# A change to a kernel

A Trainium2 kernel in raw Bass for eight cores. Each change is traced through the code before it is run; then its result is given, and at the end why.

## The inputs

From the reference program:

~~~python
kernel_name = 'mk_sandwich_d1_jaxref_1024_4b3356'
def setup_inputs(seed: int = 0):
    np.random.seed(seed)
    _w = jnp.asarray
    def _L0_attn_setup():
        import jax, jax.numpy as jnp
        import numpy as np
        B, S, D = (4, 2048, 1024)
        key = jax.random.key(seed)
        ks = jax.random.split(key, 7)
        s = 1.0 / np.sqrt(D)
        return {'x': jax.random.normal(ks[0], (B, S, D), dtype=jnp.float32), 'Wq': jax.random.normal(ks[1], (D, D), dtype=jnp.float32) * s, 'bq': jnp.zeros((D,), dtype=jnp.float32), 'Wk': jax.random.normal(ks[2], (D, D), dtype=jnp.float32) * s, 'bk': jnp.zeros((D,), dtype=jnp.float32), 'Wv': jax.random.normal(ks[3], (D, D), dtype=jnp.float32) * s, 'bv': jnp.zeros((D,), dtype=jnp.float32)}
    _L0_attn_in = _L0_attn_setup()
    def _L0_ffn_setup():
        import jax, jax.numpy as jnp
        import numpy as np
        from jax import lax
        DIM = 1024
        N_EXPERTS = 16
        TOPK = 4
        N_GROUPS = 4
        TOPK_GROUPS = 2
        ROUTE_SCALE = 1.0
        INTER = 512
        SHARED_INTER = 2 * INTER
        def _gate(x, gate_w):
            T = x.shape[0]
            logits = x @ gate_w.T
            scores = jax.nn.softmax(logits.astype(jnp.float32), axis=-1)
            original_scores = scores
            g = scores.reshape(T, N_GROUPS, N_EXPERTS // N_GROUPS)
            group_scores = g.max(axis=-1)
            _, gidx = lax.top_k(group_scores, TOPK_GROUPS)
            gmask = jnp.zeros_like(group_scores).at[jnp.arange(T)[:, None], gidx].set(1.0)
            masked = (g * gmask[..., None]).reshape(T, N_EXPERTS)
            _, indices = lax.top_k(masked, TOPK)
            weights = jnp.take_along_axis(original_scores, indices, axis=1)
            weights = weights * ROUTE_SCALE
            return (weights.astype(x.dtype), indices)
        key = jax.random.key(seed)
        ks = jax.random.split(key, 8)
        s = lambda fan_in: 1.0 / np.sqrt(fan_in)
        return {'x': jax.random.normal(ks[0], (2, 1024, DIM), dtype=jnp.float32), 'gate_w': jax.random.normal(ks[1], (N_EXPERTS, DIM), dtype=jnp.float32) * s(DIM), 'w1': jax.random.normal(ks[2], (N_EXPERTS, DIM, INTER), dtype=jnp.float32) * s(DIM), 'w2': jax.random.normal(ks[3], (N_EXPERTS, INTER, DIM), dtype=jnp.float32) * s(INTER), 'w3': jax.random.normal(ks[4], (N_EXPERTS, DIM, INTER), dtype=jnp.float32) * s(DIM), 'ws1': jax.random.normal(ks[5], (DIM, SHARED_INTER), dtype=jnp.float32) * s(DIM), 'ws2': jax.random.normal(ks[6], (SHARED_INTER, DIM), dtype=jnp.float32) * s(SHARED_INTER), 'ws3': jax.random.normal(ks[7], (DIM, SHARED_INTER), dtype=jnp.float32) * s(DIM)}
    _L0_ffn_in = _L0_ffn_setup()
    _d = {
        "L0_attn_x": _L0_attn_in["x"],
        "L0_attn_Wq": _L0_attn_in["Wq"],
        "L0_attn_bq": _L0_attn_in["bq"],
        "L0_attn_Wk": _L0_attn_in["Wk"],
        "L0_attn_bk": _L0_attn_in["bk"],
        "L0_attn_Wv": _L0_attn_in["Wv"],
        "L0_attn_bv": _L0_attn_in["bv"],
        "L0_ffn_gate_w": _L0_ffn_in["gate_w"],
        "L0_ffn_w1": _L0_ffn_in["w1"],
        "L0_ffn_w2": _L0_ffn_in["w2"],
        "L0_ffn_w3": _L0_ffn_in["w3"],
        "L0_ffn_ws1": _L0_ffn_in["ws1"],
        "L0_ffn_ws2": _L0_ffn_in["ws2"],
        "L0_ffn_ws3": _L0_ffn_in["ws3"],
    }
    _x0 = _d["L0_attn_x"]
    _d["L0_attn_x"] = jax.random.normal(jax.random.fold_in(jax.random.key(seed), 1), (16, 2048, 1024), dtype=_x0.dtype)
    del _x0
    return _d
~~~

## The kernel

This version passes the check below. Parts that the changes do not touch are left out, as marked.

~~~python
import numpy as np
import contextlib
import concourse.bass as bass
import concourse.mybir as mybir
from concourse.bass_utils import run_bass_kernel_spmd
F32 = mybir.dt.float32
BF16 = mybir.dt.bfloat16
I32 = mybir.dt.int32
U32 = mybir.dt.uint32
AF = mybir.ActivationFunctionType
ALU = mybir.AluOpType
AX = mybir.AxisListType
P = 128
D = 1024
DS = D // P
INTER = 512
NEXP = 16
TOPK = 4
EPS = 1e-5
NCORES = 8
NB = 2
S = 2048
TT = S // P
NT = NB * TT
NTOK = NB * S
CH = 512
NCH = S // CH
ISQ = 1.0 / 32.0
FAR = 4096
RT = (NTOK * TOPK - 256) // 256 + NEXP
NI = 2 * RT
NBLK = NTOK // 256
NA = 4
UNITS = [("A", k) for k in range(NA)] + [("R", i) for i in range(RT)] + [("B", k) for k in range(NA, NBLK)]
NU = len(UNITS)
FIRST_B = NA + RT
HALVES = [1 if kind == "R" else 2 for kind, _ in UNITS]
H0 = [sum(HALVES[:n]) for n in range(NU)]
PAIRS = []
# ... lines 40 to 44 left out
COMB = [2 * blk + q for _, blk, _ in PAIRS for q in range(2)]
def roots_at(p):
    turn, _, kind = PAIRS[p]
    return (turn, 2) if kind == "B" else (turn + 1, 1)
def norm_at(p):
    return roots_at(p + 1) if p + 1 < len(PAIRS) else (NU, 3)
class Chain:
    def __init__(self, eng, sem):
        self.eng = eng
        self.sem = sem
        self.n = 0
    def after(self, instruction):
        instruction.then_inc(self.sem, 1)
        self.n += 1
        self.eng.wait_ge(self.sem, self.n)
def y_bank(n, q, dh):
    c = 4 * n + 2 * q + dh
    return 5 + c % 2 if n < NA else 4 + c % 3
def y_before(n, q, dh):
    for c in range(4 * n + 2 * q + dh - 1, -1, -1):
        m, r = divmod(c, 4)
        if y_bank(m, r // 2, r % 2) == y_bank(n, q, dh):
            return m, r // 2, r % 2
    return None
def build():
    nc = bass.Bass("TRN2", target_bir_lowering=False, dynamic_dma_scratch_size=8192)
    x_in = nc.dram_tensor("x", [NTOK, D], F32, kind="ExternalInput").ap()
    Wq = nc.dram_tensor("Wq", [D, D], F32, kind="ExternalInput").ap()
    Wk = nc.dram_tensor("Wk", [D, D], F32, kind="ExternalInput").ap()
    Wv = nc.dram_tensor("Wv", [D, D], F32, kind="ExternalInput").ap()
    bqd = nc.dram_tensor("bq", [DS, P], F32, kind="ExternalInput").ap()
    bkd = nc.dram_tensor("bk", [DS, P], F32, kind="ExternalInput").ap()
    bvd = nc.dram_tensor("bv", [1, D], F32, kind="ExternalInput").ap()
    gate_w = nc.dram_tensor("gate_w", [NEXP, D], F32, kind="ExternalInput").ap()
    w1 = nc.dram_tensor("w1", [NEXP, D, INTER], F32, kind="ExternalInput").ap()
    w2 = nc.dram_tensor("w2", [NEXP, INTER, D], F32, kind="ExternalInput").ap()
    w3 = nc.dram_tensor("w3", [NEXP, D, INTER], F32, kind="ExternalInput").ap()
    ws1 = nc.dram_tensor("ws1", [D, 2 * INTER], F32, kind="ExternalInput").ap()
    ws2 = nc.dram_tensor("ws2", [2 * INTER, D], F32, kind="ExternalInput").ap()
    ws3 = nc.dram_tensor("ws3", [D, 2 * INTER], F32, kind="ExternalInput").ap()
    out_t = nc.dram_tensor("out", [NTOK, D], F32, kind="ExternalOutput").ap()
    x1d = nc.dram_tensor("x1d", [NTOK, D], F32, kind="Internal").ap()
    xn2d = nc.dram_tensor("xn2d", [NTOK, D], BF16, kind="Internal").ap()
    zd = nc.dram_tensor("zd", [NA * 256, D], F32, kind="Internal").ap()
    yd = nc.dram_tensor("yd", [RT * 256, D], F32, kind="Internal").ap()
    wb1 = nc.dram_tensor("wb1", [NEXP * P, 4096], BF16, kind="Internal").ap()
    wb3 = nc.dram_tensor("wb3", [NEXP * P, 4096], BF16, kind="Internal").ap()
    wb2 = nc.dram_tensor("wb2", [NEXP * P, 4096], BF16, kind="Internal").ap()
    with contextlib.ExitStack() as ctx:
        ent = ctx.enter_context
        def sb(name, cols, dt):
            return ent(nc.sbuf_tensor(name, [P, cols], dt))
        identb = sb("identb", P, BF16)
# ... lines 98 to 100 left out
        bq3 = sb("bq3", 24, BF16)
# ... lines 102 to 111 left out
        EK = sb("EK", NT * TOPK, F32)
        bvr = sb("bvr", D, F32)
        urep = sb("urep", D, BF16)
        XNB = sb("XNB", 2048, BF16)
        XS = sb("XS", 2048, F32)
        RA = sb("RA", 16384, F32)
        RV = sb("RV", 16384, BF16)
        RG = sb("RG", 8192, F32)
        RX = sb("RX", 16384, BF16)
        RM = sb("RM", 8192, BF16)
        RT_ = sb("RT", 8192, BF16)
        PS = ent(nc.psum_tensor("PS", [P, 4096], F32))
        def sem(name):
            return ent(nc.semaphore(name))
        def ring(name, n):
            return [sem(f"{name}{i}") for i in range(n)]
        d_small, d_wv, d_wq, d_wk = sem("d_small"), sem("d_wv"), sem("d_wq"), sem("d_wk")
# ... lines 129 to 133 left out
        t_setup, t_wvT, t_T, t_V, t_u, t_b, t_M, t_G = [sem("t_" + n) for n in ("setup", "wvT", "T", "V", "u", "b", "M", "G")]
        t_sc, t_av, t_gt, t_gm = [sem("t_" + n) for n in ("sc", "av", "gt", "gm")]
        t_x, t_h1, t_h3, t_y, t_p1, t_tot, t_oh = [sem("t_" + n) for n in ("x", "h1", "h3", "y", "p1", "tot", "oh")]
        v_own, v_bq, v_bG, v_st1, v_n1, v_r, v_V = [sem("v_" + n) for n in ("own", "bq", "bG", "st1", "n1", "r", "V")]
# ... lines 138 to 140 left out
        s_setup, s_wvT, s_sd1, s_xnT, s_u, s_M, s_G, s_exp = [sem("s_" + n) for n in ("setup", "wvT", "sd1", "xnT", "u", "M", "G", "exp")]
# ... lines 142 to 147 left out
        Wv_b, Wq_b, Wk_b = RAb[:, 0:8192], RAb[:, 8192:16384], RAb[:, 16384:24576]
        XS0 = RA[:, 12288:16384]
        Ab = RAb
        xnT, GT, V, M, WvT = RX, RGb, RV, RM, RT_
# ... lines 152 to 212 left out
        Y = [RA[:, 10240 + i * 1024:10240 + (i + 1) * 1024] for i in range(4)]
        Xg = [RT_[:, i * 2048:(i + 1) * 2048] for i in range(3)]
        XT = [XS[:].bitcast(BF16)[:, i * 2048:(i + 1) * 2048] for i in range(2)]
# ... lines 216 to 218 left out
        def bank(i, w=1):
            return PS[:, i * 512:(i + w) * 512]
        def bankb(i):
            return PS[:, i * 512:(i + 1) * 512].bitcast(BF16)
        def rows(t, i, n=P):
            return t[i * n:(i + 1) * n, :]
        def blocks(ap, a):
            return ap.rearrange("p (a t) -> p a t", a=a)
        def col(ap, i):
            return ap[:, i:i + 1]
        def mean(s):
            return lnm[:, 4 * s:4 * s + 1]
        def var(s):
            return lnm[:, 4 * s + 1:4 * s + 2]
        def rstd(s):
            return lnm[:, 4 * s + 2:4 * s + 3]
        def mrstd(s):
            return lnm[:, 4 * s + 3:4 * s + 4]
        def xnb(gti):
            if gti < TT:
                return xnb0[:, gti * D:(gti + 1) * D]
            return XNB[:, (gti % 2) * D:(gti % 2 + 1) * D]
        def xs(gti):
            if gti < TT:
                return XS0[:, (gti % 4) * D:(gti % 4 + 1) * D]
            return XS[:, (gti % 2) * D:(gti % 2 + 1) * D]
        def xs_landed(eng, gti):
            if gti < TT:
                eng.wait_ge(d_x0[gti % 4], 16 * (gti // 4 + 1))
            else:
                eng.wait_ge(d_x1[gti % 2], 16 * ((gti - TT) // 2 + 1))
        def y_evicted(eng, n, q, dh):
            kind, i = UNITS[n]
            if kind == "A":
                eng.wait_ge(s_y, 4 * n + 2 * q + dh + 1)
            elif kind == "R" and dh == 0:
                eng.wait_ge(s_y, 4 * NA + 2 * i + q + 1)
            elif kind == "R":
                eng.wait_ge(v_y, 2 * i + q + 1)
            else:
                eng.wait_ge(v_z, 4 * (n - FIRST_B) + 2 * q + dh + 1)
        def xg_landed(eng, n):
            routed = UNITS[n][0] == "R"
            turns = [m for m in range(n % 3, n + 1, 3) if (UNITS[m][0] == "R") == routed]
            eng.wait_ge((d_xg if routed else d_xs)[n % 3], 32 * len(turns))
        def all_stored(eng):
            for i in range(4):
                eng.wait_ge(d_y[i], 16 * len([m for m in range(2 * FIRST_B) if m % 4 == i]))
        @block.sync
        def _(q):
# ... lines 269 to 280 left out
            def load_residual(i):
                q.dma_start(out=xr[i % 4], in_=rows(x_in, i)).then_inc(d_xr[i % 4], 16)
            def store_xn2(i):
                q.wait_ge(g_xb, i + 1)
                q.dma_start(out=rows(xn2d, i), in_=xn2b[i % 2]).then_inc(d_xns[i % 2], 16)
            for b in range(NB):
# ... lines 287 to 289 left out
                for kb in range(TT):
# ... lines 291 to 302 left out
                    if b == 1 and kb == 3:
                        q.wait_ge(t_V, NT)
                        for k in range(2):
                            q.wait_ge(d_xns[k], 16 * (TT // 2))
# ... lines 307 to 311 left out
            def load_rows(n):
                q.wait_ge(t_x, 2 * (n - 3) + 2)
                for k in range(2):
                    q.wait_ge(d_xns[k], 16 * (NT // 2))
                for h in range(2):
                    q.dma_start(out=Xg[n % 3][:, h * D:(h + 1) * D],
                                in_=rows(xn2d, 2 * UNITS[n][1] + h)).then_inc(d_xs[n % 3], 16)
            def store_y(n):
                kind, i = UNITS[n]
                for h in range(2):
                    m = 2 * n + h
                    if kind == "A":
                        q.wait_ge(s_y, 4 * n + 2 * h + 2)
                        dst = rows(zd, 2 * i + h)
                    else:
                        q.wait_ge(s_y, 4 * NA + 2 * i + h + 1)
                        q.wait_ge(v_y, 2 * i + h + 1)
                        dst = rows(yd, 2 * i + h)
                    q.dma_start(out=dst, in_=Y[m % 4]).then_inc(d_y[m % 4], 16)
            for n in range(FIRST_B):
                if 3 <= n + 2 < NA or n + 2 >= FIRST_B:
# ... lines 333 to 336 left out
            def finish(pair):
                for h in range(2):
                    c = 2 * pair + h
                    q.wait_ge(g_o, c + 1)
                    q.dma_start(out=rows(out_t, COMB[c]), in_=x1l[c % 4]).then_inc(d_out[c % 4], 16)
# ... lines 342 to 353 left out
                        if c >= 4:
                            q.wait_ge(g_o, c - 3)
                        q.dma_start(out=acc[c % 4], in_=rows(zd, COMB[c])).then_inc(d_z[c % 4], 16)
                if pair >= 1:
                    finish(pair - 1)
            finish(len(PAIRS) - 1)
            for i in range(4):
                q.wait_ge(d_out[i], 16 * NT // 4)
        @block.gpsimd
        def _(g):
            own = Chain(g, g_own)
            last_w, last_x, last_y = g.to_reg(NEXP * P - 1), g.to_reg(NTOK - 1), g.to_reg(RT * 256 - 1)
            for h in range(2):
                g.dma_start(out=blocks(Wv_b, DS)[:, 4 * h:4 * h + 4, :],
                            in_=Wv[512 * h:512 * h + 512, :].rearrange("(a p) d -> p a d", p=P)).then_inc(d_wv, 16)
            g.memset(identb[:], 0.0)
            g.memset(identf[:], 0.0)
            g.memset(epsc[:], EPS)
            own.after(g.iota(smx[:, 0:16].bitcast(I32), pattern=[[1, 16]], base=0, channel_multiplier=0))
            own.after(g.tensor_copy(iota16[:], smx[:, 0:16].bitcast(I32)))
            own.after(g.iota(smx[:, 0:1].bitcast(I32), pattern=[[1, 1]], base=0, channel_multiplier=1))
            g.tensor_copy(pcol[:], smx[:, 0:1].bitcast(I32))
            g.affine_select(out=identb[:], in_=identb[:], compare_op=ALU.not_equal,
                            fill=1.0, base=0, pattern=[[-1, P]], channel_multiplier=1)
            g.affine_select(out=identf[:], in_=identf[:], compare_op=ALU.not_equal,
                            fill=1.0, base=0, pattern=[[-1, P]], channel_multiplier=1).then_inc(g_const, 1)
            for W, dst, landed in ((Wq, Wq_b, d_wq), (Wk, Wk_b, d_wk)):
                for h in range(2):
                    g.dma_start(out=blocks(dst, DS)[:, 4 * h:4 * h + 4, :],
                                in_=W[512 * h:512 * h + 512, :].rearrange("(a p) d -> p a d", p=P)).then_inc(landed, 16)
            def convert(k):
                e, piece = divmod(k, 3)
                if k >= 4:
                    g.wait_ge(d_cast[k % 4], 16 * (k // 4))
                src, dst, na = ((w1, wb1, 8), (w3, wb3, 8), (w2, wb2, 4))[piece]
                g.dma_start(out=rows(dst, e).rearrange("p (a i) -> p a i", a=na),
                            in_=src[e].rearrange("(a p) i -> p a i", p=P)).then_inc(d_cast[k % 4], 16)
            turns = iter(range(3 * NEXP))
            def convert_next(ready, value):
                g.wait_ge(ready, value)
                convert(next(turns))
            for j in (1, 6, 11):
                convert_next(t_M, j)
            for b in range(NB):
                if b == 1:
                    for j in (1, 4, 7, 10, 13):
                        convert_next(t_V, TT + j)
                for j in (1, 6, 11, 16, 21, 26):
                    convert_next(t_G, b * NCH * DS + j)
                for j in (1, 2, 4, 5, 7, 8, 10, 11, 13, 14, 15):
                    convert_next(t_sc, b * TT + j)
                if b == 1:
                    g.wait_ge(v_n1, NT)
                    g.memset(Lt, 1.0)
                    g.memset(onesb, 1.0)
# ... lines 409 to 413 left out
                    g.wait_ge(t_G, 2 * NCH * DS)
                    for W, dst, na in ((ws1, SW1, 8), (ws3, SW3, 8), (ws2, SW2, 8)):
                        for h in range(2):
                            g.dma_start(out=blocks(dst[:, 0:8192], na)[:, 4 * h:4 * h + 4, :],
                                        in_=W[512 * h:512 * h + 512, :].rearrange("(a p) d -> p a d", p=P)
                                        ).then_inc(d_sw, 16)
                for kb in range(TT):
# ... lines 421 to 424 left out
                    g.tensor_copy(xn2b[kb % 2], tb[kb % 2]).then_inc(g_xb, 1)
                    if b == 0 and kb in (1, 4, 7, 10, 13, 15):
                        convert(next(turns))
            assert next(turns, None) is None
            def load_w(dst, src, i, landed):
                g.indirect_dma_start(out=dst, out_offset=None, in_=src,
                                     in_offset=bass.IndirectOffsetOnAxis(ap=col(widx, i), axis=0),
                                     bounds_check=last_w, oob_is_err=False).then_inc(landed, 16)
            def gather_x(n):
                i = UNITS[n][1]
                g.wait_ge(t_x, 2 * (n - 3) + 2)
                for h in range(2):
                    g.indirect_dma_start(out=Xg[n % 3][:, h * D:(h + 1) * D], out_offset=None, in_=xn2d,
                                         in_offset=bass.IndirectOffsetOnAxis(ap=col(lidx, 2 * i + h), axis=0),
                                         bounds_check=last_x, oob_is_err=False).then_inc(d_xg[n % 3], 16)
# ... lines 440 to 466 left out
            def gather_y(c):
                if c >= 2:
                    g.wait_ge(v_c, c - 1)
                for k in range(TOPK):
                    g.indirect_dma_start(out=yg[c % 2][:, k * D:(k + 1) * D], out_offset=None, in_=yd,
                                         in_offset=bass.IndirectOffsetOnAxis(ap=col(posi, 4 * COMB[c] + k), axis=0),
                                         bounds_check=last_y, oob_is_err=False).then_inc(d_yg[c % 2], 16)
            def add_x1(c):
                g.wait_ge(s_nrm, c + 1)
                g.wait_ge(d_x1l[c % 4], 16 * (c // 4 + 1))
                g.tensor_tensor(out=x1l[c % 4], in0=acc[c % 4], in1=x1l[c % 4], op=ALU.add).then_inc(g_o, 1)
# ... lines 478 to 483 left out
            for c in range(NT - 4, NT):
                add_x1(c)
        @block.tensor
        def _(t):
            t.wait_ge(d_small, 64)
            t.wait_ge(g_const, 1)
            t.transpose(bank(7)[:, 0:8], RA[0:DS, 12288:12288 + P], identf[0:DS, 0:DS])
            t.transpose(bank(7)[:, 8:16], RA[0:DS, 13312:13312 + P], identf[0:DS, 0:DS])
            for j in range(DS):
                ins = t.transpose(bank(7)[:, 16 + j * 16:32 + j * 16], RA[0:NEXP, 14336 + j * P:14336 + (j + 1) * P],
                                  identf[0:NEXP, 0:NEXP])
            ins.then_inc(t_setup, 1)
            t.wait_ge(d_wv, 32)
            for dt in range(DS):
                if dt == 0:
                    t.wait_ge(s_setup, 1)
                if dt >= 2:
                    t.wait_ge(s_wvT, dt - 1)
                for a in range(DS):
                    ins = t.transpose(bankb(6 + dt % 2)[:, a * P:(a + 1) * P],
                                      Wv_b[:, a * D + dt * P:a * D + (dt + 1) * P], identb[:])
                ins.then_inc(t_wvT, 1)
            def rows_T(gti):
                t.wait_ge(v_n1, gti + 1)
                if gti < TT:
                    if gti < 2:
                        t.wait_ge(s_wvT, 7 + gti)
                    else:
                        t.wait_ge(s_xnT, gti - 1)
                else:
                    t.wait_ge(s_xnT, gti)
                pb = 6 + gti % 2 if gti < TT else 7
                for a in range(DS):
                    ins = t.transpose(bankb(pb)[:, a * P:(a + 1) * P], xnb(gti)[:, a * P:(a + 1) * P], identb[:])
                ins.then_inc(t_T, 1)
            def values(gti):
                tile = gti % TT
                t.wait_ge(s_xnT, gti + 1)
                if gti == 0:
                    t.wait_ge(s_wvT, DS)
                if gti >= 2:
                    t.wait_ge(v_V, gti - 1)
                if tile < 2 and gti >= TT:
                    t.wait_ge(v_x1, gti - 1)
                for eh in range(2):
                    for dt in range(DS):
                        ins = t.matmul(bank(2 * (gti % 2) + eh), xnT[:, dt * S + tile * P:dt * S + (tile + 1) * P],
                                       WvT[:, dt * D + eh * 512:dt * D + (eh + 1) * 512],
                                       start=(dt == 0), stop=(dt == DS - 1))
                ins.then_inc(t_V, 1)
            def project(b):
                for cc in range(NCH):
                    for j in range(DS):
                        k = (b * NCH + cc) * DS + j
                        if k >= 2:
                            t.wait_ge(s_G, k - 1)
                        if k < 2:
                            t.wait_ge(s_M, 16)
                            t.wait_ge(s_xnT, TT)
                        if b == 1 and cc == 0 and j < 2:
                            t.wait_ge(s_xfT, TT)
                        for dt in range(DS):
                            ins = t.matmul(bank(4 + k % 2), M[:, dt * D + j * P:dt * D + (j + 1) * P],
                                           xnT[:, dt * S + cc * CH:dt * S + (cc + 1) * CH],
                                           start=(dt == 0), stop=(dt == DS - 1))
                        ins.then_inc(t_G, 1)
            def scores(b):
                for qb in range(TT):
                    i = b * TT + qb
                    if qb == 0:
                        t.wait_ge(s_G, (b + 1) * NCH * DS)
                        t.wait_ge(v_V, (b + 1) * TT)
                    if qb >= 2:
                        t.wait_ge(s_exp, i - 1)
                    if b == 1 and qb == 1:
                        t.wait_ge(s_lg, TT)
                    for kc in range(4):
                        for dt in range(DS):
                            ins = t.matmul(bank(4 * (qb % 2) + kc), GT[:, dt * S + qb * P:dt * S + (qb + 1) * P],
                                           xnT[:, dt * S + kc * CH:dt * S + (kc + 1) * CH],
                                           start=(dt == 0), stop=(dt == DS - 1))
                    ins.then_inc(t_sc, 1)
            def attend(b, kb):
# ... lines 567 to 579 left out
            def gate_T(i):
                t.wait_ge(s_xn2, i + 1)
                if i >= 1:
                    t.wait_ge(s_xfT, i)
                for a in range(DS):
                    ins = t.transpose(bank(4 + a // 4)[:, (a % 4) * P:(a % 4 + 1) * P],
                                      tb[i % 2][:, a * P:(a + 1) * P], identf[:])
                ins.then_inc(t_gt, 1)
            def gate_mm(i):
                t.wait_ge(s_xfT, i + 1)
                if i >= 1:
                    t.wait_ge(s_lg, i)
                for a in range(DS):
                    ins = t.matmul(bank(6)[:, 0:NEXP], xfT[:, a * P:(a + 1) * P],
                                   gwT[:, a * NEXP:(a + 1) * NEXP], start=(a == 0), stop=(a == DS - 1))
                ins.then_inc(t_gm, 1)
            def attend_all(b):
                for kb in range(TT):
                    i = b * TT + kb
                    attend(b, kb)
                    if b == 0 and kb >= 1:
                        rows_T(TT + kb - 1)
                    if kb >= 2:
                        gate_T(i - 2)
                    if kb >= 3:
                        gate_mm(i - 3)
                if b == 0:
                    rows_T(NT - 1)
            rows_T(0)
            rows_T(1)
            for gti in range(TT):
                if gti + 2 < TT:
                    rows_T(gti + 2)
                values(gti)
            t.wait_ge(d_wq, 32)
            t.wait_ge(v_bq, 1)
            for h in range(2):
                for a in range(DS):
                    ins = t.matmul(bank(4 + h), bkb[:, a * P:(a + 1) * P], Wq_b[:, a * D + h * 512:a * D + (h + 1) * 512],
                                   start=(a == 0), stop=(a == DS - 1))
            ins.then_inc(t_u, 1)
            t.wait_ge(d_wk, 32)
            t.wait_ge(s_xnT, TT)
            for j in range(DS):
                for a in range(DS):
                    ins = t.matmul(bank(6)[:, 3 * j:3 * j + 3], Wk_b[:, a * D + j * P:a * D + (j + 1) * P],
                                   bq3[:, 3 * a:3 * a + 3], start=(a == 0), stop=(a == DS - 1))
            ins.then_inc(t_b, 1)
            for i in range(DS):
                for h in range(2):
                    k = 2 * i + h
                    if k == 0:
                        t.wait_ge(s_u, 1)
                    if k >= 2:
                        t.wait_ge(s_M, k - 1)
                    for a in range(DS):
                        ins = t.matmul(bank(4 + k % 2), Wq_b[:, a * D + i * P:a * D + (i + 1) * P],
                                       Wk_b[:, a * D + h * 512:a * D + (h + 1) * 512],
                                       start=(a == 0), stop=(a == DS - 1))
                    ins.then_inc(t_M, 1)
            project(0)
            scores(0)
            attend_all(0)
            for gti in range(TT, NT):
                values(gti)
                if gti == TT + 2:
                    gate_T(14)
                    gate_mm(13)
                if gti == TT + 4:
                    gate_T(15)
                    gate_mm(14)
                if gti == TT + 6:
                    gate_mm(15)
# ... lines 653 to 655 left out
            def unit_T(n, q):
                kind, i = UNITS[n]
                xg_landed(t, n)
                if n == 0 and q == 0:
                    t.wait_ge(s_xnT, NT)
                if 2 * n + q >= 1:
                    t.wait_ge(s_xT, 2 * n + q)
                for a in range(DS):
                    ins = t.transpose(bankb(7)[:, a * P:(a + 1) * P], Xg[n % 3][:, q * D + a * P:q * D + (a + 1) * P], identb[:])
                ins.then_inc(t_x, 1)
            def hidden(n, hf, first):
                kind, i = UNITS[n]
                hh = H0[n] + hf
                if kind == "R":
                    t.wait_ge(d_w1 if first else d_w3, 16 * (i + 1))
                elif n == 0 and hf == 0:
                    t.wait_ge(d_sw, 96)
                if hf == 0 and first:
                    t.wait_ge(s_xT, 2 * n + 2)
                W = (W1 if first else W3) if kind == "R" else (SW1 if first else SW3)
                wide = INTER if kind == "R" else 2 * INTER
                for j in range(2):
                    if hh >= 1 and first:
                        t.wait_ge(s_silu, 2 * (hh - 1) + j + 1)
                    elif hh >= 1:
# ... lines 681 to 690 left out
            def down(n):
# ... lines 692 to 695 left out
                W = W2 if kind == "R" else SW2
# ... lines 697 to 711 left out
            def slots(tt):
                t.wait_ge(v_I, tt + 1)
                for k in range(4):
                    ins = t.matmul(bank(4)[:, 0:2 * NI], Jb[tt % 2][:, k * P:(k + 1) * P],
                                   I2[tt % 2][:, k * 2 * NI:(k + 1) * 2 * NI],
                                   start=(tt == 0 and k == 0), stop=(tt == NT - 1 and k == 3))
                ins.then_inc(t_oh, 1)
# ... lines 719 to 759 left out
        def _(s):
            s.wait_ge(t_setup, 1)
            s.copy(bqk[:], bank(7)[:, 0:16])
            s.copy(gwT[:], bank(7)[:, 16:144]).then_inc(s_setup, 1)
            def sd(slot, ready, done, n=1):
                s.wait_ge(*ready)
                if n == 1:
                    s.activation(rstd(slot), var(slot), AF.Sqrt, bias=col(epsc, 0)).then_inc(done, 1)
                else:
                    v4 = lnm[:, 4 * slot:4 * (slot + n)].rearrange("p (s c) -> p s c", c=4)
                    s.activation(v4[:, :, 2:3], v4[:, :, 1:2], AF.Sqrt, bias=col(epsc, 0)).then_inc(done, 1)
            def take_xnT(gti):
                tile = gti % TT
                s.wait_ge(t_T, gti + 1)
                pb = 6 + gti % 2 if gti < TT else 7
                s.copy(blocks(xnT[:], DS)[:, :, tile * P:(tile + 1) * P], blocks(bankb(pb), DS)).then_inc(s_xnT, 1)
            def take_G(b):
                for cc in range(NCH):
                    for j in range(DS):
                        k = (b * NCH + cc) * DS + j
                        s.wait_ge(t_G, k + 1)
                        if k == 0:
                            s.wait_ge(v_bG, 1)
                            s.wait_ge(v_r, TT)
                        if b == 1 and cc == 0 and j == 0:
                            s.wait_ge(t_gm, TT)
                            for h in range(4):
                                s.wait_ge(d_x1s[h], 16 * (TT // 4))
                            for h in range(2):
                                s.wait_ge(d_xns[h], 16 * (TT // 2))
                        s.activation(GT[:, j * S + cc * CH:j * S + (cc + 1) * CH], bank(4 + k % 2), AF.Identity,
                                     bias=col(bG, j), scale=1.0).then_inc(s_G, 1)
            def soft(b):
                for qb in range(TT):
                    i = b * TT + qb
                    s.wait_ge(v_nb, i + 1)
                    if b == 0 and qb == 0:
                        s.wait_ge(t_M, 16)
                    s.activation(Ab[:, qb * S:(qb + 1) * S], bank(4 * (qb % 2), 4), AF.Exp,
                                 bias=col(smx, 8 + i % 2), scale=ISQ, accum_out=col(smx, 4 + i % 2)).then_inc(s_exp, 1)
            def take_xfT(i):
                s.wait_ge(t_gt, i + 1)
                if i >= 1:
                    s.wait_ge(t_gm, i)
                s.copy(xfT[:, 0:512], bank(4))
                s.copy(xfT[:, 512:1024], bank(5)).then_inc(s_xfT, 1)
            def take_logits(i):
                s.wait_ge(t_gm, i + 1)
                s.copy(Sc[:, i * NEXP:(i + 1) * NEXP], bank(6)[:, 0:NEXP]).then_inc(s_lg, 1)
            def normalize(i):
                sd(4 + i % 2, (v_stb, i + 1), s_sdb)
                s.wait_ge(v_mb, i + 1)
                if i >= 2:
                    s.wait_ge(t_gt, i - 1)
                    s.wait_ge(g_xb, i - 1)
                s.activation(tb[i % 2], xr[i % 4], AF.Identity, bias=mrstd(4 + i % 2),
                             scale=rstd(4 + i % 2)).then_inc(s_xn2, 1)
            def attended(b):
                if b == 0:
                    sd(0, (v_st1, TT + 1), s_sd1)
                for kb in range(TT):
                    i = b * TT + kb
                    if kb >= 1:
                        normalize(i - 1)
                    sd(2 + kb % 2, (v_sta, i + 1), s_sda)
                    if b == 0 and kb >= 1:
                        take_xnT(TT + kb - 1)
                    if kb >= 2:
                        take_xfT(i - 2)
                    if kb >= 3:
                        take_logits(i - 3)
                    if b == 0 and kb + 1 < TT:
                        sd((kb + 1) % 2, (v_st1, TT + kb + 2), s_sd1)
                normalize(b * TT + TT - 1)
                if b == 0:
                    take_xnT(NT - 1)
            sd(0, (v_st1, 1), s_sd1)
            sd(1, (v_st1, 2), s_sd1)
            for dt in range(DS):
                s.wait_ge(t_wvT, dt + 1)
                s.copy(WvT[:, dt * D:(dt + 1) * D], bankb(6 + dt % 2)).then_inc(s_wvT, 1)
            for gti in range(TT):
                take_xnT(gti)
                if gti + 2 < TT:
                    sd(gti % 2, (v_st1, gti + 3), s_sd1)
            s.wait_ge(t_u, 1)
            s.copy(urep[:], bank(4, 2)).then_inc(s_u, 1)
            for k in range(16):
                s.wait_ge(t_M, k + 1)
                s.copy(M[:, k * 512:(k + 1) * 512], bank(4 + k % 2)).then_inc(s_M, 1)
            take_G(0)
            soft(0)
            attended(0)
            take_xfT(14)
            take_logits(13)
            take_xfT(15)
            take_logits(14)
            take_logits(15)
            s.wait_ge(v_lmax, 1)
            s.activation(Sc[:, 0:256], Sc[:, 0:256], AF.Exp).then_inc(s_lexp, 1)
            take_G(1)
            soft(1)
            attended(1)
            def take_XT(n, q):
                s.wait_ge(t_x, 2 * n + q + 1)
                if n >= 2:
                    s.wait_ge(t_h3, 2 * (H0[n - 2] + HALVES[n - 2]))
                s.copy(blocks(XT[n % 2], DS)[:, :, q * P:(q + 1) * P], blocks(bankb(7), DS)).then_inc(s_xT, 1)
            def silus(n, hf):
                hh = H0[n] + hf
                for j in range(2):
                    s.wait_ge(t_h1, 2 * hh + j + 1)
                    if hh >= 2:
                        s.wait_ge(v_mul, 2 * (hh - 2) + j + 1)
                    s.activation(silu[hh % 2][:, j * 512:(j + 1) * 512], bank(j), AF.Silu).then_inc(s_silu, 1)
            def take_y(n):
                kind, i = UNITS[n]
                for q in range(2):
                    m = 2 * n + q
                    for dh in range(2 if kind == "A" else 1):
                        s.wait_ge(t_y, 4 * n + 2 * q + dh + 1)
                        if m >= 4:
                            s.wait_ge(d_y[m % 4], 16 * (m // 4))
                        s.copy(Y[m % 4][:, dh * 512:(dh + 1) * 512], bank(y_bank(n, q, dh))).then_inc(s_y, 1)
            def combined(n, half):
                for p in range(len(PAIRS)):
                    c = 2 * p
                    if roots_at(p) == (n, half):
                        sd(6 + c % 4, (v_stc, c + 2), s_sdc, 2)
                for p in range(len(PAIRS)):
                    if norm_at(p) == (n, half):
                        for c in (2 * p, 2 * p + 1):
                            s.wait_ge(v_mc, c + 1)
                            s.activation(acc[c % 4], acc[c % 4], AF.Identity, bias=mrstd(6 + c % 4),
                                         scale=rstd(6 + c % 4)).then_inc(s_nrm, 1)
            take_XT(0, 0)
            take_XT(0, 1)
            for n in range(NU):
                if n + 1 < NU and n != NA - 1:
                    take_XT(n + 1, 0)
                silus(n, 0)
# ... lines 901 to 924 left out
        def _(v):
            own = Chain(v, v_own)
            def stats(slot, src, done):
                v.bn_stats(lnb[:, 12 * slot:12 * slot + 6], src[:, 0:512])
                own.after(v.bn_stats(lnb[:, 12 * slot + 6:12 * slot + 12], src[:, 512:1024]))
                v.bn_aggr(lnm[:, 4 * slot:4 * slot + 2], lnb[:, 12 * slot:12 * slot + 12]).then_inc(done, 1)
            def inverse(slot, ready):
                v.wait_ge(*ready)
                own.after(v.reciprocal(rstd(slot), rstd(slot)))
                return v.tensor_scalar(out=mrstd(slot), in0=mean(slot), scalar1=rstd(slot), scalar2=-1.0,
                                       op0=ALU.mult, op1=ALU.mult)
            def stats1(gti):
                xs_landed(v, gti)
                stats(gti % 2, xs(gti), v_st1)
            def norm1(gti):
                own.after(inverse(gti % 2, (s_sd1, gti + 1)))
                if gti >= TT + 2:
                    v.wait_ge(t_T, gti - 1)
                v.tensor_scalar(out=xnb(gti), in0=xs(gti), scalar1=rstd(gti % 2), scalar2=mrstd(gti % 2),
                                op0=ALU.mult, op1=ALU.add).then_inc(v_n1, 1)
            def key_share(gti):
                v.wait_ge(v_n1, gti + 1)
                if gti >= 1:
                    v.wait_ge(v_r, gti)
                out = junk if gti < TT else xs(gti).bitcast(BF16)[:, 0:D]
                v.scalar_tensor_tensor(out=out, in0=xnb(gti), scalar=1.0, in1=urep[:], op0=ALU.mult, op1=ALU.mult,
                                       accum_out=col(rq, gti)).then_inc(v_r, 1)
            def take_V(gti):
                tile = gti % TT
                v.wait_ge(t_V, gti + 1)
                if gti == 0:
                    v.wait_ge(d_small, 64)
                v.tensor_tensor(out=V[:, tile * D:(tile + 1) * D], in0=bank(2 * (gti % 2), 2), in1=bvr[:],
                                op=ALU.add).then_inc(v_V, 1)
            def peak(i):
                nm, t1, nb = col(smx, i % 2), col(smx, 2 + i % 2), col(smx, 8 + i % 2)
                v.wait_ge(t_sc, i + 1)
                own.after(v.reduce_max(nm, bank(4 * (i % 2), 4), axis=AX.X, negate=True))
                own.after(v.tensor_tensor(out=t1, in0=nm, in1=col(rq, i), op=ALU.subtract))
                v.tensor_scalar(out=nb, in0=t1, scalar1=col(rq, i), scalar2=ISQ, op0=ALU.add, op1=ALU.mult).then_inc(v_nb, 1)
            def scale_V(i):
                tile = i % TT
                v.wait_ge(s_exp, i + 1)
                own.after(v.reciprocal(col(smx, 6 + i % 2), col(smx, 4 + i % 2)))
                v.tensor_scalar(out=V[:, tile * D:(tile + 1) * D], in0=V[:, tile * D:(tile + 1) * D],
                                scalar1=col(smx, 6 + i % 2), scalar2=None, op0=ALU.mult).then_inc(v_vs, 1)
            def soft(b):
                for qb in range(TT):
                    peak(b * TT + qb)
                    if qb >= 1:
                        scale_V(b * TT + qb - 1)
                scale_V(b * TT + TT - 1)
            def attended(i):
                bk = 2 * (i % 2)
                own.after(v.reciprocal(rstd(2 + i % 2), rstd(2 + i % 2)))
                v.tensor_scalar(out=col(nma, i), in0=mean(2 + i % 2), scalar1=rstd(2 + i % 2), scalar2=None, op0=ALU.mult)
                v.wait_ge(d_xr[i % 4], 16 * (i // 4 + 1))
                v.scalar_tensor_tensor(out=xr[i % 4], in0=bank(bk, 2), scalar=rstd(2 + i % 2), in1=xr[i % 4],
                                       op0=ALU.mult, op1=ALU.add).then_inc(v_x1, 1)
                v.wait_ge(v_x1, i + 1)
                stats(4 + i % 2, xr[i % 4], v_stb)
# ... lines 986 to 1093 left out
            def owners():
                c79 = cmp79.rearrange("p (i e) -> p i e", e=NEXP)
                own.after(v.tensor_tensor(out=c79, in0=end_e.rearrange("p (o e) -> p o e", o=1).to_broadcast([P, RT, NEXP]),
                                          in1=iota158[:, 0:RT].rearrange("p (i o) -> p i o", o=1).to_broadcast([P, RT, NEXP]),
                                          op=ALU.is_le))
                own.after(v.tensor_reduce(out=eti, in_=c79, axis=AX.X, op=ALU.add))
                own.after(v.tensor_scalar(out=eti, in0=eti, scalar1=float(NEXP - 1), scalar2=None, op0=ALU.min))
                v.memset(wif[:, 0:1], 0.0)
                own.after(v.tensor_tensor(out=wif[:, 1:RT], in0=eti[:, 1:RT], in1=eti[:, 0:RT - 1], op=ALU.is_equal))
                own.after(v.tensor_scalar(out=wif, in0=wif, scalar1=float(FAR), scalar2=col(pcol, 0), op0=ALU.mult, op1=ALU.add))
                own.after(v.scalar_tensor_tensor(out=wif, in0=eti, scalar=float(P), in1=wif, op0=ALU.mult, op1=ALU.add))
                own.after(v.tensor_copy(widx, wif))
# ... lines 1106 to 1127 left out
            def lists():
                v.wait_ge(t_oh, NT)
                own.after(v.tensor_copy(lof, bank(4)[:, 0:NI]))
                v.scalar_tensor_tensor(out=lidx, in0=bank(4)[:, NI:2 * NI], scalar=float(P), in1=lof,
                                       op0=ALU.mult, op1=ALU.add).then_inc(v_idx, 1)
            def weights():
                wf = w4.rearrange("p (t k) -> p k t", k=4)
                for k in range(4):
                    own.after(v.tensor_tensor(out=ptmp.rearrange(e_t, e=NEXP), in0=eq[k].rearrange(e_t, e=NEXP),
                                              in1=Sc[:].rearrange("p (t e) -> p e t", e=NEXP), op=ALU.mult))
                    ins = v.tensor_reduce(out=wf[:, k:k + 1, :].rearrange("p o t -> p (o t)"),
                                          in_=ptmp.rearrange("p (e t) -> p t e", e=NEXP), axis=AX.X, op=ALU.add)
                    if k < 3:
                        own.after(ins)
                ins.then_inc(v_idx, 1)
                v.wait_ge(v_idx, 2)
            def muls(n, hf):
                hh = H0[n] + hf
                for j in range(2):
                    v.wait_ge(t_h3, 2 * hh + j + 1)
                    v.wait_ge(s_silu, 2 * hh + j + 1)
                    if n >= 2:
                        v.wait_ge(t_y, 4 * (n - 1))
                    v.tensor_tensor(out=ab[n % 2][:, hf * 1024 + j * 512:hf * 1024 + (j + 1) * 512],
                                    in0=silu[hh % 2][:, j * 512:(j + 1) * 512], in1=bank(2 + j), op=ALU.mult).then_inc(v_mul, 1)
            def take_y(n):
                for q in range(2):
                    m = 2 * n + q
                    v.wait_ge(t_y, 4 * n + 2 * q + 2)
                    v.wait_ge(d_y[m % 4], 16 * (m // 4))
                    v.tensor_copy(Y[m % 4][:, 512:1024], bank(y_bank(n, q, 1))).then_inc(v_y, 1)
            def wk(c, k):
                return col(w4, 4 * COMB[c] + k)
            def combine_first(c, n):
# ... lines 1162 to 1166 left out
                if kind == "A":
                    v.wait_ge(d_z[c % 4], 16 * len([k for k in range(c + 1) if k % 4 == c % 4 and PAIRS[k // 2][2] == "A"]))
                    own.after(v.scalar_tensor_tensor(out=a, in0=y[:, 0:D], scalar=wk(c, 0), in1=a, op0=ALU.mult, op1=ALU.add))
                else:
# ... lines 1171 to 1175 left out
            def combine_rest(c, n):
                a, y = acc[c % 4], yg[c % 2]
                if UNITS[n][0] == "B":
                    v.wait_ge(v_z, 4 * (n - FIRST_B) + 2 * (c % 2) + 2)
                for k in (1, 2):
                    own.after(v.scalar_tensor_tensor(out=a, in0=y[:, k * D:(k + 1) * D], scalar=wk(c, k), in1=a,
                                                     op0=ALU.mult, op1=ALU.add))
                v.scalar_tensor_tensor(out=a, in0=y[:, 3 * D:4 * D], scalar=wk(c, 3), in1=a,
                                       op0=ALU.mult, op1=ALU.add).then_inc(v_c, 1)
                v.wait_ge(v_c, c + 1)
                stats(6 + c % 4, a, v_stc)
            def combine_inverse(pair):
                for h in range(2):
                    c = 2 * pair + h
                    own.after(inverse(6 + c % 4, (s_sdc, pair + 1)))
                    v.tensor_tensor(out=mrstd(6 + c % 4), in0=mrstd(6 + c % 4), in1=col(nma, COMB[c]),
                                    op=ALU.subtract).then_inc(v_mc, 1)
            v.wait_ge(s_setup, 1)
            b3 = bq3[:].rearrange("p (a c) -> p a c", c=3)
            bqc = bqk[:, 0:8].rearrange("p (a c) -> p a c", c=1)
            v.wait_ge(g_const, 1)
            left = smx[:, 0:8].rearrange("p (a c) -> p a c", c=1)
            own.after(v.tensor_copy(b3[:, :, 0:1], bqc))
            own.after(v.tensor_tensor(out=left, in0=bqc, in1=b3[:, :, 0:1], op=ALU.subtract))
            own.after(v.tensor_copy(b3[:, :, 1:2], left))
            own.after(v.tensor_tensor(out=left, in0=left, in1=b3[:, :, 1:2], op=ALU.subtract))
            v.tensor_copy(b3[:, :, 2:3], left)
            v.tensor_copy(bkb.rearrange("p (a j) -> p a j", a=DS),
                          bqk[:, 8:16].rearrange("p (a c) -> p a c", c=1).to_broadcast([P, DS, P])).then_inc(v_bq, 1)
            stats1(0)
            stats1(1)
            for gti in range(TT):
                norm1(gti)
                if gti + 2 < TT:
                    stats1(gti + 2)
                if gti >= 2:
                    take_V(gti - 2)
            take_V(TT - 2)
            take_V(TT - 1)
            v.wait_ge(s_u, 1)
            for gti in range(TT):
                key_share(gti)
            v.wait_ge(t_b, 1)
            v.tensor_reduce(out=bG[:], in_=bank(6)[:, 0:24].rearrange("p (j c) -> p j c", c=3), axis=AX.X,
                            op=ALU.add).then_inc(v_bG, 1)
            soft(0)
            residuals(0)
            for gti in range(TT, NT):
                take_V(gti)
            choose(0)
            soft(1)
# ... lines 1227 to 1256 left out
            for n in range(FIRST_B, NU + 1):
                for p, (turn, _, kind) in enumerate(PAIRS):
                    if turn == n and kind == "B":
                        combine_first(2 * p, n - 1)
                        combine_first(2 * p + 1, n - 1)
# ... lines 1262 to 1302 left out
~~~

## The check

Each version is built for the chip and then run in the instruction-level simulator with its race detector on. The run must end, and the outputs must be finite and agree with the reference within bounds. A version can fail by a data race, a semaphore race, a deadlock, NaN or inf, wrong values, a read of memory that it has not written, or a refusal by the build. The simulator fills memory that was never written with NaN and refuses most reads of bytes that still belong to an earlier tile.

## Change 1, to the kernel above

~~~diff
--- before.py
+++ after.py
@@ -363,9 +363,10 @@
         def _(g):
             own = Chain(g, g_own)
             last_w, last_x, last_y = g.to_reg(NEXP * P - 1), g.to_reg(NTOK - 1), g.to_reg(RT * 256 - 1)
-            for h in range(2):
-                g.dma_start(out=blocks(Wv_b, DS)[:, 4 * h:4 * h + 4, :],
-                            in_=Wv[512 * h:512 * h + 512, :].rearrange("(a p) d -> p a d", p=P)).then_inc(d_wv, 16)
+            for W, dst, landed in ((Wq, Wq_b, d_wq), (Wk, Wk_b, d_wk), (Wv, Wv_b, d_wv)):
+                for h in range(2):
+                    g.dma_start(out=blocks(dst, DS)[:, 4 * h:4 * h + 4, :],
+                                in_=W[512 * h:512 * h + 512, :].rearrange("(a p) d -> p a d", p=P)).then_inc(landed, 16)
             g.memset(identb[:], 0.0)
             g.memset(identf[:], 0.0)
             g.memset(epsc[:], EPS)
@@ -377,10 +378,6 @@
                             fill=1.0, base=0, pattern=[[-1, P]], channel_multiplier=1)
             g.affine_select(out=identf[:], in_=identf[:], compare_op=ALU.not_equal,
                             fill=1.0, base=0, pattern=[[-1, P]], channel_multiplier=1).then_inc(g_const, 1)
-            for W, dst, landed in ((Wq, Wq_b, d_wq), (Wk, Wk_b, d_wk)):
-                for h in range(2):
-                    g.dma_start(out=blocks(dst, DS)[:, 4 * h:4 * h + 4, :],
-                                in_=W[512 * h:512 * h + 512, :].rearrange("(a p) d -> p a d", p=P)).then_inc(landed, 16)
             def convert(k):
                 e, piece = divmod(k, 3)
                 if k >= 4:
@@ -392,8 +389,8 @@
             def convert_next(ready, value):
                 g.wait_ge(ready, value)
                 convert(next(turns))
-            for j in (1, 6, 11):
-                convert_next(t_M, j)
+            for j in (10, 13, 16):
+                convert_next(t_V, j)
             for b in range(NB):
                 if b == 1:
                     for j in (1, 4, 7, 10, 13):
@@ -493,16 +490,6 @@
                 ins = t.transpose(bank(7)[:, 16 + j * 16:32 + j * 16], RA[0:NEXP, 14336 + j * P:14336 + (j + 1) * P],
                                   identf[0:NEXP, 0:NEXP])
             ins.then_inc(t_setup, 1)
-            t.wait_ge(d_wv, 32)
-            for dt in range(DS):
-                if dt == 0:
-                    t.wait_ge(s_setup, 1)
-                if dt >= 2:
-                    t.wait_ge(s_wvT, dt - 1)
-                for a in range(DS):
-                    ins = t.transpose(bankb(6 + dt % 2)[:, a * P:(a + 1) * P],
-                                      Wv_b[:, a * D + dt * P:a * D + (dt + 1) * P], identb[:])
-                ins.then_inc(t_wvT, 1)
             def rows_T(gti):
                 t.wait_ge(v_n1, gti + 1)
                 if gti < TT:
@@ -605,12 +592,6 @@
                         gate_mm(i - 3)
                 if b == 0:
                     rows_T(NT - 1)
-            rows_T(0)
-            rows_T(1)
-            for gti in range(TT):
-                if gti + 2 < TT:
-                    rows_T(gti + 2)
-                values(gti)
             t.wait_ge(d_wq, 32)
             t.wait_ge(v_bq, 1)
             for h in range(2):
@@ -619,12 +600,6 @@
                                    start=(a == 0), stop=(a == DS - 1))
             ins.then_inc(t_u, 1)
             t.wait_ge(d_wk, 32)
-            t.wait_ge(s_xnT, TT)
-            for j in range(DS):
-                for a in range(DS):
-                    ins = t.matmul(bank(6)[:, 3 * j:3 * j + 3], Wk_b[:, a * D + j * P:a * D + (j + 1) * P],
-                                   bq3[:, 3 * a:3 * a + 3], start=(a == 0), stop=(a == DS - 1))
-            ins.then_inc(t_b, 1)
             for i in range(DS):
                 for h in range(2):
                     k = 2 * i + h
@@ -637,6 +612,28 @@
                                        Wk_b[:, a * D + h * 512:a * D + (h + 1) * 512],
                                        start=(a == 0), stop=(a == DS - 1))
                     ins.then_inc(t_M, 1)
+            t.wait_ge(d_wv, 32)
+            for dt in range(DS):
+                if dt == 0:
+                    t.wait_ge(s_setup, 1)
+                if dt >= 2:
+                    t.wait_ge(s_wvT, dt - 1)
+                for a in range(DS):
+                    ins = t.transpose(bankb(6 + dt % 2)[:, a * P:(a + 1) * P],
+                                      Wv_b[:, a * D + dt * P:a * D + (dt + 1) * P], identb[:])
+                ins.then_inc(t_wvT, 1)
+            rows_T(0)
+            rows_T(1)
+            for gti in range(TT):
+                if gti + 2 < TT:
+                    rows_T(gti + 2)
+                values(gti)
+            t.wait_ge(s_xnT, TT)
+            for j in range(DS):
+                for a in range(DS):
+                    ins = t.matmul(bank(6)[:, 3 * j:3 * j + 3], Wk_b[:, a * D + j * P:a * D + (j + 1) * P],
+                                   bq3[:, 3 * a:3 * a + 3], start=(a == 0), stop=(a == DS - 1))
+            ins.then_inc(t_b, 1)
             project(0)
             scores(0)
             attend_all(0)
@@ -835,6 +832,11 @@
                     take_xnT(NT - 1)
             sd(0, (v_st1, 1), s_sd1)
             sd(1, (v_st1, 2), s_sd1)
+            s.wait_ge(t_u, 1)
+            s.copy(urep[:], bank(4, 2)).then_inc(s_u, 1)
+            for k in range(16):
+                s.wait_ge(t_M, k + 1)
+                s.copy(M[:, k * 512:(k + 1) * 512], bank(4 + k % 2)).then_inc(s_M, 1)
             for dt in range(DS):
                 s.wait_ge(t_wvT, dt + 1)
                 s.copy(WvT[:, dt * D:(dt + 1) * D], bankb(6 + dt % 2)).then_inc(s_wvT, 1)
@@ -842,11 +844,6 @@
                 take_xnT(gti)
                 if gti + 2 < TT:
                     sd(gti % 2, (v_st1, gti + 3), s_sd1)
-            s.wait_ge(t_u, 1)
-            s.copy(urep[:], bank(4, 2)).then_inc(s_u, 1)
-            for k in range(16):
-                s.wait_ge(t_M, k + 1)
-                s.copy(M[:, k * 512:(k + 1) * 512], bank(4 + k % 2)).then_inc(s_M, 1)
             take_G(0)
             soft(0)
             attended(0)
@@ -1208,10 +1205,10 @@
                 norm1(gti)
                 if gti + 2 < TT:
                     stats1(gti + 2)
-                if gti >= 2:
-                    take_V(gti - 2)
-            take_V(TT - 2)
-            take_V(TT - 1)
+                if gti >= 8:
+                    take_V(gti - 8)
+            for gti in range(TT - 8, TT):
+                take_V(gti)
             v.wait_ge(s_u, 1)
             for gti in range(TT):
                 key_share(gti)
~~~

### Trace

1. The diff, hunk by hunk.
 - gpsimd, first hunk: the six weight DMAs become one loop, in the order Wq, Wk, Wv (`Wq_b`, `Wk_b`, `Wv_b` in `RAb`; `d_wq`, `d_wk`, `d_wv`), ahead of the memsets.
 - gpsimd, second hunk: the old Wq/Wk loop goes.
 - gpsimd, third hunk: three conversions are paced by `t_V` at 10, 13, 16 instead of `t_M` at 1, 6, 11.
 - tensor, four hunks: the `t_wvT` transposes (banks 6, 7), the `rows_T`/`values` loop (banks 0 to 3, 6, 7) and the `t_b` matmuls (bank 6) move behind the `t_u` matmuls (banks 4, 5) and the `t_M` matmuls (banks 4, 5).
 - scalar, two hunks: the `urep` and `M` copies move ahead of the `WvT` and `xnT` copies.
 - vector: in the first loop `take_V` lags by 8 tiles instead of 2, and the tail takes the last eight.

2. Weight loads. `Wv_b` is `RAb[:, 0:8192]`, `Wq_b` 8192 to 16384, `Wk_b` 16384 to 24576, so the three are disjoint. `XS0` is `RA[:, 12288:16384]` in F32, which starts at bf16 column 24576, clear of `Wk_b`. Each semaphore still receives 2 x 16 = 32, and the tensor queue still has `t.wait_ge(d_wq, 32)`, `t.wait_ge(d_wk, 32)` and `t.wait_ge(d_wv, 32)` before the matching reads. The DMAs cast F32 to BF16 and stay on gpsimd, as the Trainium skill's DMA page requires of a cast. These loads hold.

3. Can the tensor queue reach the moved `t_u` matmuls safely? They wait `d_wq` 32 and `v_bq` 1. Vector raises `v_bq` after `s_setup` and `g_const`, and scalar raises `s_setup` first in its queue. No earlier printed access uses banks 4 or 5; the setup transposes use bank 7. Nothing wrong here.

4. Can the `t_M` matmuls run before values exist? Trip k = 0 waits `s_u` 1. Scalar now reaches that copy after `sd(0, (v_st1, 1), s_sd1)` and `sd(1, (v_st1, 2), s_sd1)`. Vector issues `stats1(0)` and `stats1(1)` right after `v_bq`, waiting only on the x loads of the sync queue. Trip k = 2 waits `s_M` 1, the last trip k = 15 waits `s_M` 14, and scalar copies in the same order. After this `t_M` = 16 and `s_M` = 16. No cycle appears among these lines; the sync loads are partly left out.

5. The moved `t_wvT` block. dt = 0 waits `s_setup` 1, which guards bank 7; dt = 2 waits `s_wvT` 1; dt = 7 waits `s_wvT` 6. Scalar, past the `M` copies, waits `t_wvT` dt + 1 and raises `s_wvT` to 8. `rows_T(0)` waits `s_wvT` 7 and `rows_T(1)` waits 8 before reusing banks 6 and 7. Ordered.

6. Do the `values` gates agree with the longer lag of `take_V`? The gate is:
 `if gti >= 2: t.wait_ge(v_V, gti - 1)`
 It protects banks `2 * (gti % 2) + eh`, of which there are two pairs. So `values(2)` needs `v_V` >= 1, meaning `take_V(0)` has finished. In vector the new lines are:
 `if gti >= 8: take_V(gti - 8)`
 `take_V(0)` therefore sits in trip gti = 8, behind `norm1(0)` to `norm1(8)`. The question is whether vector can get through `norm1(8)` while the tensor queue stands at `values(2)`.

7. The tensor queue by hand. `rows_T(0)`, `rows_T(1)`; trip 0: `rows_T(2)`, `values(0)`; trip 1: `rows_T(3)`, `values(1)`; trip 2: `rows_T(4)`, then `values(2)`, which waits `v_V` 1. At that point `t_T` can be at most 5 and `t_V` at most 2. `rows_T(5)` belongs to trip 3, behind `values(2)` in the same instruction stream, so the wait holds it back.

8. The scalar queue by hand. `s_sd1` starts with 2 from the two leading `sd` calls. After `take_xnT(gti)` it issues `sd(gti % 2, (v_st1, gti + 3), s_sd1)`, giving `s_sd1` = gti + 3. `take_xnT(gti)` waits `t_T` gti + 1. With `t_T` = 5 the last to run is `take_xnT(4)`, after which `s_sd1` = 7 given `v_st1` 7. `take_xnT(5)` waits `t_T` 6 and stops.

9. The vector queue by hand. `norm1(gti)` begins with `inverse(gti % 2, (s_sd1, gti + 1))`. `norm1(6)` needs `s_sd1` 7, which is met. Vector then does `stats1(8)`, raising `v_st1` to 9; at gti = 6 the condition `gti >= 8` is false, so no `take_V` runs. `norm1(7)` needs `s_sd1` 8, which needs `take_xnT(5)`, which needs `t_T` 6, which needs `rows_T(5)`, which needs `values(2)`, which needs `v_V` 1, which needs `take_V(0)`, which stands behind `norm1(7)` and `norm1(8)`. The circle is closed.

10. Can another increment break it? `v_V` is raised only in `take_V` among the printed lines, all on vector. `t_T` is raised only in `rows_T`. `s_sd1` is raised only by scalar's `sd` calls, whose other uses lie in `attended(0)`, later on the same queue. No printed line supplies the missing count. With the former lag, `take_V(0)` came in trip gti = 2, needing only `norm1(2)` and so `s_sd1` 3, which `t_T` 1 allowed; the lag of 8 exceeds the two bank pairs.

11. The conversion pacing: `convert_next(t_V, 10)` is a plain wait with `t_V` frozen at 2, so gpsimd halts too, as a consequence of the circle. It is no separate fault: had the loop run, `t_V` would pass 10, 13 and 16 before the second batch's `TT + 1` = 17.

12. The late `t_b` matmuls: bank 6 is last read by `take_xnT(14)`, and `t.wait_ge(s_xnT, TT)` comes before them, so the bank is free. `project(0)` on banks 4 and 5 waits `s_M` 16. The exponentials over `Ab`, which cover the weights, wait `v_nb`, which follows `t_sc` and so the whole weight phase on the tensor queue. These close, though execution does not get that far.

13. Weighing. No unordered access or bad operand is found in the printed lines ahead of `values(2)`. The stop there depends on counts alone and not on timing: tensor at `v_V` 1, scalar at `t_T` 6, vector at `s_sd1` 8. The forecast is a deadlock on every schedule.

Verdict before the run: it deadlocks (chance of passing: 2 in 100).

### Result

The version deadlocked.

~~~text
DeadlockException: Deadlock detected!
simulate(): machine quiescent with 5 timeline(s) still parked — deadlock:
  Core 0: PE waits for DVE, DVE waits for ACT, ACT waits for PE.
  Core 0: PE is stuck at I-2612 (EventSemaphore, just before kernel.py:517): v_V (Sem177) is 0 and must be >= 1. DVE I-21846 (TensorTensor, kernel.py:954) would add 1, but comes 24 instructions after I-21822, where DVE is stuck; 31 more instructions would add to it.
  Core 0: DVE is stuck at I-21822 (EventSemaphore, just before kernel.py:930): s_sd1 (Sem199) is 7 and must be >= 8. ACT I-19133 (Activation, kernel.py:764) would add 1, but comes 3 instructions after I-19130, where ACT is stuck; 24 more instructions would add to it.
  Core 0: ACT is stuck at I-19130 (EventSemaphore, just before kernel.py:772): t_T (Sem154) is 5 and must be >= 6. PE I-2638 (Matmult, kernel.py:504) would add 1, but comes 26 instructions after I-2612, where PE is stuck; 26 more instructions would add to it.
  Core 0: PL is stuck at I-1060 (EventSemaphore, just before kernel.py:386): t_V (Sem155) is 2 and must be >= 10. PE I-2628 (Matmult, kernel.py:517) would add 1, but comes 16 instructions after I-2612, where PE is stuck; 29 more instructions would add to it.
  Core 0: SP is stuck at I-69 (EventSemaphore, just before kernel.py:277): v_n1 (Sem175) is 7 and must be >= 8. DVE I-21827 (TensorScalarPtr, kernel.py:940) would add 1, but comes 5 instructions after I-21822, where DVE is stuck; 24 more instructions would add to it.
~~~

## Trying a fix

Step 9 found this circle: PE at v_V 0 of 1, DVE at s_sd1 7 of 8, ACT at t_T 5 of 6. The lag of 8 sets it off. `take_V(0)` must follow `norm1(6)` at the latest, so a lag of 6 suffices and keeps most of the change.

~~~diff
--- before.py
+++ after.py
@@ -1206,7 +1206,7 @@
                 if gti + 2 < TT:
                     stats1(gti + 2)
-                if gti >= 8:
-                    take_V(gti - 8)
-            for gti in range(TT - 8, TT):
+                if gti >= 6:
+                    take_V(gti - 6)
+            for gti in range(TT - 6, TT):
                 take_V(gti)
             v.wait_ge(s_u, 1)
~~~

`take_V(k)` now follows `norm1(k + 6)`, which needs `s_sd1` k + 7 and so `t_T` k + 5; `rows_T(k + 4)` supplies that just before `values(k + 2)` waits for `v_V` k + 1. Ten takes in the loop and six in the tail make 16. There is no slack beyond 6, though the counts close in every trip. The remaining risk is an overlap in left-out buffers such as `junk` or `bkb`, exposed by the earlier `M` copies; the printed waits make it small. Chance of passing: 90 in 100.

The patched version passed the check.

The run confirms that a lag of 6 ends; the patched version was not run on a chip. It cures the circle, adds no wait, and gives up two of the eight trips of lag. "No slack beyond 6" and "must follow `norm1(6)`" hold only for the printed scalar order: `sd` needs only `v_st1`, so earlier `sd` calls are another place to mend. The risk named for `junk` and `bkb` guessed at left-out lines.

## Why change 1 failed

Each engine passes its own waits in order, so a count that a queue needs cannot come from an instruction behind a wait for that queue's own later work. The rule comes from the code and the message. Before the change, `take_V(gti - 2)` kept `take_V(0)` in trip 2. The Trainium skill's hang page lists unsatisfiable semaphore waits as a cause of hangs, so a chip would hang too (not run).

The trace in hindsight. The forecast was right, and steps 6 to 9 decided it. The result settles step 10's search for another increment: each of the three waits names an increment that lies behind a stuck instruction. It also confirms step 11: PL is parked as a consequence. SP, parked at `v_n1` 7 of 8, is likewise a consequence, which the trace did not list. Step 10's remark that the lag of 8 "exceeds the two bank pairs" is true but not sufficient for the hang, since the patched version's lag of 6 exceeds them as well and passes. Step 4 leaned on partly left-out sync loads; the counts reached show that they did not stop the run.

To carry over. When a consumer is delayed by more loop trips in one engine's queue, list the counts that the extra trips need before it and check that none comes from work that the producer reaches only after its wait for that consumer; a count from its work before that wait is safe, as `t_T` 5 is for `norm1(6)` here. Here the count ran through a third queue, so follow the waits across all of them.
